# A change to a kernel

A Trainium2 kernel in raw Bass. Each change is traced through the code before it is run; then its result is given, and at the end why.

## The inputs

The reference program's inputs, by name, type and shape:

~~~text
x: float32 [32, 56, 56, 128]
L0_conv_norm1_g: float32 [128]
L0_conv_norm1_b: float32 [128]
L0_conv_qkv_w: float32 [384, 128]
L0_conv_qkv_b: float32 [384]
L0_conv_rel_pos_table: float32 [169, 16]
L0_conv_proj_w: float32 [128, 128]
L0_conv_proj_b: float32 [128]
L0_conv_norm2_g: float32 [128]
L0_conv_norm2_b: float32 [128]
L0_conv_fc1_w: float32 [512, 128]
L0_conv_fc1_b: float32 [512]
L0_conv_fc2_w: float32 [128, 512]
L0_conv_fc2_b: float32 [128]
~~~

## The kernel

This version passes the check below. Parts that the changes do not touch are left out, as marked.

~~~python
from contextlib import ExitStack
import numpy as np
import concourse.bass as bass
from concourse import mybir
F32 = mybir.dt.float32
F16 = mybir.dt.float16
ALU = mybir.AluOpType
ACT = mybir.ActivationFunctionType
AX_X = mybir.AxisListType.X
B, H, W, C = 32, 56, 56, 128
WS, SS = 7, 3
NH = 16
HD = C // NH
HID = 4 * C
CH = HID // C
NW = W // WS
WT = WS * WS
BT = NW * WT
NU = NW // 2
TP = 2 * W
PAIRS_OF_IMAGES = B // 2
BANDS = H // WS
STEPS = BANDS * PAIRS_OF_IMAGES
EDGE = (BANDS - 1) * PAIRS_OF_IMAGES
HB = NH // 2
NG, NR = 4, 4
GQ, EQ = 4, 4
HP = 64
MAX_ROW = 3
MASK_ROWS = 2 * WT
BIAS_ROWS = MASK_ROWS + 8
KP = HP + WT
VC = 32
EPS = 1e-5
HALVES = ((0, 4), (4, 7))
FC2_PARTS = ((0, 3), (3, 7))
HT = WS * TP // 2
W_SCALE = 64.0
LOW_SCALE = 2048.0
def swin_block_kernel(nc, x, wqT, wkT, wvT, wvpT, wpT, w1T, w2T, cols, rows, table_k, table_q, ident, eye,
                      mxq_fixed, own_rows, parts, classes_k, classes_q, spread, out):
    xr = x.rearrange("b h w c -> (b h) w c")
    outr = out.rearrange("b h w c -> (b h) w c")
    ctx = ExitStack()
    def sb(name, shape, dt=F32):
        return ctx.enter_context(nc.sbuf_tensor(name, shape, dt))
    def sem(name):
        return ctx.enter_context(nc.semaphore(name))
    with ctx:
        w_p = sb("w_p", [C, C])
        wq_hi, wq_lo, wk_hi, wk_lo, wv_hi, wv_lo = (
            sb(n, [C, C], F16) for n in ("wq_hi", "wq_lo", "wk_hi", "wk_lo", "wv_hi", "wv_lo"))
        w1_hi, w1_lo = (sb(n, [C, HID], F16) for n in ("w1_hi", "w1_lo"))
        w2_hi, w2_lo = (sb(n, [C, CH, C], F16) for n in ("w2_hi", "w2_lo"))
        col = sb("col", [C, 7 + CH])
        G1, B1, G2, B2, BQ, BK, BV, BF = range(8)
        proj_b = sb("proj_b", [TP, C])
        fc2_b = sb("fc2_b", [TP, C])
        idn = sb("idn", [C, C])
        eye_k = sb("eye_k", [C, 4, 2, HP], F16)
        own = sb("own", [C, 2])
        is_part = sb("is_part", [C, 2])
        bias = sb("bias", [C, 2, HB * WT], F16)
        scrap = sb("scrap", [1, 1])
        half = sb("half", [TP, WS])
        x_in = sb("x_in", [TP, WS, C])
        st1, st2 = sb("st1", [TP, WS, 6]), sb("st2", [TP, WS, 6])
        mv1, mv2 = sb("mv1", [TP, WS, 2]), sb("mv2", [TP, WS, 2])
        ve1, ve2 = sb("ve1", [TP, WS]), sb("ve2", [TP, WS])
        rs1, rs2 = sb("rs1", [TP, WS]), sb("rs2", [TP, WS])
        mr1, mr2 = sb("mr1", [TP, WS]), sb("mr2", [TP, WS])
        nm1, nm2 = sb("nm1", [TP, WS]), sb("nm2", [TP, WS])
        z1, z2 = x_in, sb("z2", [TP, WS, C])
        yT_hi, yT_lo = ([sb(f"{n}{e}", [C, NW, 2, HP], F16) for e in range(2)] for n in ("yT_hi", "yT_lo"))
        q_hi, q_lo, k_hi, k_lo = (sb(n, [C, NW, 2, WT], F16) for n in ("q_hi", "q_lo", "k_hi", "k_lo"))
        mx_q = [sb(f"mx_q{e}", [C, GQ, 2 * BT], F16) for e in range(2)]
        mx_k = sb("mx_k", [C, GQ, EQ, 2 * BT], F16)
        st_q = [sb(f"st_q{e}", [C, EQ, GQ, 2 * BT], F16) for e in range(2)]
        st_k = [sb(f"st_k{e}", [C, GQ, 2 * BT], F16) for e in range(2)]
        neg_max = sb("neg_max", [C, EQ, NG, NW])
        neg_maxT = sb("neg_maxT", [C, 2, WT], F16)
        v_own = sb("v_own", [C, NW, NH, VC])
        probs = sb("probs", [C, 4, NH * WT])
        pv_sb = sb("pv_sb", [C, NG, BT])
        oT_raw = sb("oT_raw", [C, 2, BT])
        sums = sb("sums", [C, 2, WT])
        r_hi, r_lo = (sb(n, [C, 2, WT], F16) for n in ("r_hi", "r_lo"))
        r_rows = sb("r_rows", [2 * NH, NW, 2 * WT], F16)
# ... lines 89 to 102 left out
        strips_k, strips_q = (nc.dram_tensor(n, [WS, NH, (2 * WS - 1) * WS], F32, kind="Internal").ap()
                              for n in ("strips_k", "strips_q"))
        ps = ctx.enter_context(nc.psum_tensor("ps", [C, 8, 512], F32))
        def tokens_of(bank):
            return ps[:, bank:bank + 2, :].rearrange("p b (i c) -> p (b i) c", c=C)
        maxT_ps = ps[:, 6, NG * 2 * WT:NG * 2 * WT + KP]
        bp_ps, sums_ps = ps[0:TP, 6, 0:C], ps[:, 7, 2 * C:4 * C]
        (s_w, s_const, s_x, s_st1, s_ln1, s_ve1, s_rs1, s_mr1, s_nm1, s_z1, s_t1, s_qk, s_hi, s_lo,
         s_v, s_vown, s_mx_dma, s_rows, s_max, s_maxT, s_negT, s_st_dma, s_neg_dma, s_st, s_exp, s_pv,
         s_pv_sb, s_o_dma, s_sum_dma, s_rsum, s_r_hi, s_r_rest, s_r_lo, s_rr_dma, s_spread, s_oT, s_proj,
# ... lines 113 to 128 left out
        N_MX, N_ST, N_NEG, N_O, N_SUM, N_RR = (16 * k for k in (5, 15, 4, 2, 2, 2))
        def v_place(im, b):
            rows_ = slice(HP * im, HP * im + WT)
            return v_own[rows_, 4 * b:4 * b + 4, :, :].rearrange("p w h (d s) -> p w h d s", s=4)[:, :, :, :, im]
        def v_made(im, b):
            rows_ = slice(HP * im, HP * im + WT)
            return ps[rows_, 7 - b, :].rearrange("p (w h d) -> p w h d", w=4, h=NH)
        def exists(n):
            return 0 <= n < STEPS
        def past(n, k):
            return n > k
        def loads(n, edge):
            return 64 * (n + 1) - 32 * EDGE if edge else 32 * (n + 1)
        def band_dmas(eng, dram, tile, n, edge, store, signal):
            for im in range(2):
                if edge:
                    base = (n - EDGE) * (2 * H) + im * H
                    pieces = ((base + H - WS + SS, 0, WS - SS), (base, WS - SS, SS))
                else:
                    base = (n % PAIRS_OF_IMAGES) * (2 * H) + (n // PAIRS_OF_IMAGES) * WS + SS + im * H
                    pieces = ((base, 0, WS),)
                for row, i0, k in pieces:
                    d = dram[bass.ds(row, k), :, :].rearrange("r w c -> w r c")
                    s = tile[W * im:W * im + W, i0:i0 + k, :]
                    eng.dma_start(d if store else s, s if store else d).then_inc(signal, 16)
        def turns(body):
            for t in range(-2, STEPS + 3):
                body(t, lambda n: n >= EDGE, lambda k: (t + k) % 2)
        N_W, N_CONST = 10, 7
        block = ctx.enter_context(nc.Block())
        @block.sync
        def _(sp):
            for strips, table in ((strips_k, table_k), (strips_q, table_q)):
                lines = table.rearrange("h (a b) -> (h a) b", b=2 * WS - 1)
                for j in range(WS):
                    sp.dma_start(strips[j].rearrange("h (a b) -> (h a) b", b=WS),
                                 lines[:, WS - 1 - j:2 * WS - 1 - j]).then_inc(s_bd1, 16)
            for dst, src in ((w_q, wqT), (w_k, wkT), (w_v, wvT), (w_vp, wvpT), (w_p, wpT), (w_1, w1T), (col, cols)):
                sp.dma_start(dst[:, :], src).then_inc(s_w, 16)
            sp.dma_start(w_2[:, :, :], w2T.rearrange("(a p) n -> p a n", p=C)).then_inc(s_w, 16)
            sp.dma_start(proj_b[:, :], rows[0:1, :].to_broadcast([TP, C])).then_inc(s_w, 16)
            sp.dma_start(fc2_b[:, :], rows[1:2, :].to_broadcast([TP, C])).then_inc(s_w, 16)
            sp.wait_ge(s_bd1, 16 * 2 * WS)
            sp.wait_ge(s_zero, 1)
            for i in range(WS):
                span = slice((WS - 1 - i) * WS, (WS - 1 - i) * WS + WT)
                for copy in range(2):
                    r = copy * WT + WS * i
# ... lines 177 to 180 left out
            r = 32 * (WS // 3) + 1 + WS % 3
            sp.dma_start(bias_q[r:r + 4 * 8:4, :, :], classes_k).then_inc(s_bd2, 16)
            def neg(n, heads, par):
                for e in heads:
                    row = 32 * e + MAX_ROW
                    sp.dma_start(st_q[par][row:row + 1, e, :, :].rearrange("p g c -> p (g c)"),
                                 neg_maxT[32 * e:32 * (e + 1), :, :]).then_inc(s_neg_dma, 16)
            def body(t, edge, odd):
                n = t - 1
                if exists(n):
                    if past(n, 0):
                        sp.wait_ge(s_r_lo, n)
                    sp.wait_ge(s_pv_sb, NU * (n + 1))
                    for im in range(2):
                        sp.dma_start(sums[:, im, :], pv_sb[2 + im:C:32, :, :]).then_inc(s_sum_dma, 16)
                n = t - 1
                if exists(n):
                    if past(n, 0):
                        sp.wait_ge(s_oT, n)
                    for im in range(2):
                        sp.dma_start(oT_raw[:, im, :], pv_sb[im:C:4, :, :]).then_inc(s_o_dma, 16)
                n = t
                if exists(n):
                    sp.wait_ge(s_negT, n + 1)
                    neg(n, (0, 1), odd(0))
                n = t - 1
                if exists(n):
                    if past(n, 0):
                        sp.wait_ge(s_spread, n)
                    sp.wait_ge(s_r_lo, n + 1)
                    for k, r_part in enumerate((r_hi, r_lo)):
# ... lines 212 to 214 left out
                if exists(n):
                    neg(n, (2, 3), odd(0))
                n = t + 1
                if exists(n):
                    if past(n, 0):
                        sp.wait_ge(s_rows, NW * n)
                    else:
# ... lines 222 to 228 left out
                    sp.wait_ge(s_hi, 2 * n + 2)
                    sp.dma_start(mx_q[edge(n)][0:C:4, :, :],
                                 q_hi[:, :, :, :].rearrange("c w m q -> c (w m q)")).then_inc(s_mx_dma, 16)
                n = t - 3
                if exists(n):
                    sp.wait_ge(s_fin, 2 * (n + 1))
                    band_dmas(sp, outr, y_out, n, edge(n), True, s_stored)
                n = t + 1
                if exists(n):
                    if past(n, 1):
                        sp.wait_ge(s_st, NW * (n - 1))
                    if past(n, 0):
                        sp.wait_ge(s_st_dma, N_ST * n)
                    sp.wait_ge(s_lo, 2 * (n + 1))
                    for term, (qq, kk) in enumerate(((q_hi, k_hi), (q_hi, k_lo), (q_lo, k_hi))):
                        sp.dma_start(st_k[odd(1)][term:C:4, :, :],
                                     kk[:, :, :, :].rearrange("c w m q -> c (w m q)")).then_inc(s_st_dma, 16)
                        for e in range(EQ):
                            sp.dma_start(st_q[odd(1)][32 * e + term:32 * (e + 1):4, e, :, :],
                                         qq[32 * e:32 * (e + 1), :, :, :].rearrange("c w m q -> c (w m q)")
                                         ).then_inc(s_st_dma, 16)
                n = t
                if exists(n):
                    if past(n, 0):
                        sp.wait_ge(s_x1, 2 * n)
                    band_dmas(sp, xr, x_res, n, edge(n), False, s_xres_dma)
            turns(body)
            sp.wait_ge(s_stored, loads(STEPS - 1, True))
        @block.gpsimd
        def _(pool):
            band_dmas(pool, xr, x_in, 0, False, False, s_x)
            for dst, src in ((idn, ident), (own, own_rows), (is_part, parts), (sel, spread)):
                pool.dma_start(dst[:, :], src).then_inc(s_const, 16)
            pool.dma_start(eye_k[:, :, :, :], eye).then_inc(s_const, 16)
            for e in range(2):
                pool.dma_start(mx_q[e][:, :, :], mxq_fixed[e]).then_inc(s_const, 16)
            nc.gpsimd.memset(half[:, :], -0.5)
            for e in range(2):
                nc.gpsimd.memset(st_q[e][:, :, :, :], 0.0)
                nc.gpsimd.memset(yT_hi[e][:, :, :, :], 0.0)
                nc.gpsimd.memset(yT_lo[e][:, :, :, :], 0.0)
                last = nc.gpsimd.memset(st_k[e][:, :, :], 1.0)
            last.then_inc(s_initp, 1)
            def norm(n, s_mom, mv, ve, s_ve, rs, s_rs, mr, s_mr, nm, s_nm, src, z, s_free, s_z):
                pool.wait_ge(s_mom, n + 1)
                nc.gpsimd.tensor_scalar(ve[:, :], mv[:, :, 1], 1.0, EPS, ALU.mult, ALU.add).then_inc(s_ve, 1)
                pool.wait_ge(s_ve, n + 1)
                nc.gpsimd.tensor_tensor(rs[:, :], ve[:, :], half[:, :], ALU.pow).then_inc(s_rs, 1)
                pool.wait_ge(s_rs, n + 1)
                nc.gpsimd.tensor_tensor(mr[:, :], mv[:, :, 0], rs[:, :], ALU.mult).then_inc(s_mr, 1)
                pool.wait_ge(s_mr, n + 1)
                nc.gpsimd.tensor_scalar(nm[:, :], mr[:, :], -1.0, 0.0, ALU.mult, ALU.add).then_inc(s_nm, 1)
                pool.wait_ge(s_nm, n + 1)
                if past(n, 0):
                    pool.wait_ge(s_free, n)
                for i in range(WS):
                    last = nc.gpsimd.tensor_scalar(z[:, i, :], src[:, i, :], rs[:, i:i + 1], nm[:, i:i + 1],
                                                   ALU.mult, ALU.add)
                last.then_inc(s_z, 1)
            def body(t, edge, odd):
                n = t - 1
                if exists(n):
                    if n == 0:
                        pool.wait_ge(s_w, 16 * N_W)
                        pool.wait_ge(s_init, 2)
                    pool.wait_ge(s_xres_dma, loads(n, edge(n)))
                    nc.gpsimd.tensor_tensor(x_res[:, :, :], x_res[:, :, :],
                                            proj_b[:, :].unsqueeze(1).to_broadcast([TP, WS, C]),
                                            ALU.add).then_inc(s_xres, 1)
                n = t + 2
                if exists(n) and n != 0:
                    pool.wait_ge(s_t1, n)
                    band_dmas(pool, xr, x_in, n, edge(n), False, s_x)
                n = t - 1
                if exists(n):
                    pool.wait_ge(s_rsum, n + 1)
                    if past(n, 0):
                        pool.wait_ge(s_rr_dma, N_RR * n)
                    nc.gpsimd.tensor_scalar(r_hi[:, :, :], sums[:, :, :], 1.0, 0.0,
                                            ALU.mult, ALU.add).then_inc(s_r_hi, 1)
                    pool.wait_ge(s_r_hi, n + 1)
                    nc.gpsimd.tensor_tensor(sums[:, :, :], sums[:, :, :], r_hi[:, :, :],
                                            ALU.subtract).then_inc(s_r_rest, 1)
                    pool.wait_ge(s_r_rest, n + 1)
                    nc.gpsimd.tensor_scalar(r_lo[:, :, :], sums[:, :, :], LOW_SCALE, 0.0,
                                            ALU.mult, ALU.add).then_inc(s_r_lo, 1)
                n = t - 2
                if exists(n):
                    if past(n, 0):
                        pool.wait_ge(s_fin, 2 * n)
                    nc.gpsimd.tensor_tensor(x1_b[:, :, :], x1[:, :, :],
                                            fc2_b[:, :].unsqueeze(1).to_broadcast([TP, WS, C]),
                                            ALU.add).then_inc(s_x1b, 1)
                n = t - 2
                if exists(n):
                    for c in range(CH):
                        pool.wait_ge(s_hid_hi, CH * n + c + 1)
                        nc.gpsimd.tensor_tensor(hid_lo[:, c, :], hid[:, c, :], hid_hi[:, c, :],
                                                ALU.subtract).then_inc(s_hid_lo, 1)
                n = t + 2
                if exists(n):
                    norm(n, s_ln1, mv1, ve1, s_ve1, rs1, s_rs1, mr1, s_mr1, nm1, s_nm1, x_in, z1, s_t1, s_z1)
                n = t - 1
                if exists(n):
                    norm(n, s_ln2, mv2, ve2, s_ve2, rs2, s_rs2, mr2, s_mr2, nm2, s_nm2, x1, z2, s_t2, s_z2)
            turns(body)
        @block.scalar
        def _(act):
            act.wait_ge(s_w, 16 * N_W)
            nc.scalar.mul(w_q, w_q, HD ** -0.5).then_inc(s_inita, 1)
            nc.scalar.mul(col[:, BQ:BQ + 1], col[:, BQ:BQ + 1], HD ** -0.5).then_inc(s_inita, 1)
            act.wait_ge(s_inita, 2)
            def load_table(function):
                nc.scalar.activation(scrap[:, :], col[0:1, 0:1], function)
            def exp_pair(n, w):
                if w >= 4 or past(n, 0):
                    act.wait_ge(s_pv, NU * n + w // 2 - 1)
                act.wait_ge(s_st, NW * n + w + 1)
                if w < CH and exists(n - 2):
                    act.wait_ge(s_hid_lo, CH * (n - 2) + w + 1)
                b = 2 + 2 * (w % 2)
                nc.scalar.activation(probs[0:KP, w % 4, :].rearrange("p (b c) -> p b c", b=2),
                                     ps[0:KP, b:b + 2, 0:HB * WT], ACT.Exp).then_inc(s_exp, 1)
            def copy_pv(n, u):
                act.wait_ge(s_pv, NU * n + u + 1)
                if u == 0 and past(n, 0):
                    act.wait_ge(s_o_dma, N_O * n)
                    act.wait_ge(s_sum_dma, N_SUM * n)
                nc.scalar.activation(pv_sb[:, :, 2 * u * WT:2 * (u + 1) * WT],
                                     ps[:, 6, 0:NG * 2 * WT].rearrange("p (g q) -> p g q", g=NG),
                                     ACT.Copy).then_inc(s_pv_sb, 1)
            def gelu(n, c):
                act.wait_ge(s_fc1, CH * n + c + 1)
                bank = 2 + 2 * (c % 2)
                nc.scalar.activation(hid[:, c, :].rearrange("p (b q) -> p b q", b=2), ps[:, bank:bank + 2, 0:HT],
                                     ACT.Gelu, bias=col[:, BF + c:BF + c + 1], scale=1 / W_SCALE).then_inc(s_gelu, 1)
            def body(t, edge, odd):
                if exists(t - 1):
                    copy_pv(t - 1, NU - 1)
                n = t - 2
                if exists(n):
                    act.wait_ge(s_t2, n + 1)
                    if past(n, 0):
                        act.wait_ge(s_fc1, CH * n)
                    nc.scalar.activation(h_hi[:, :].rearrange("p (i c) -> p i c", c=TP),
                                         tokens_of(2)[:, 0:WS, 0:TP], ACT.Copy).then_inc(s_h_hi, 1)
                n = t + 1
                if exists(n):
                    act.wait_ge(s_t1, n + 1)
                    if past(n, 1):
                        act.wait_ge(s_v, 2 * (n - 1))
                    else:
                        act.wait_ge(s_initp, 1)
                    src = tokens_of(0)[:, 0:WS, 0:TP].rearrange("p i (m c) -> p i m c", m=2)
                    dst = yT_hi[odd(1)][:, :, :, 0:WT].rearrange("p w m (i j) -> p w m i j", i=WS)
                    last_w = NW - 1
                    kept = WS - SS
                    def put(o, a):
                        return nc.scalar.activation(o, a, ACT.Copy)
# ... lines 388 to 399 left out
                if exists(n):
                    if past(n, 0):
                        act.wait_ge(s_mx_dma, N_MX * n)
                        act.wait_ge(s_st_dma, N_ST * n)
# ... lines 404 to 414 left out
                if exists(n):
                    if past(n, 0):
                        act.wait_ge(s_pv, NU * n)
                    else:
# ... lines 419 to 422 left out
                if exists(t):
                    for w in range(NW):
                        exp_pair(t, w)
                        if w == 0:
                            nc.scalar.activation(v_place(0, 1), v_made(0, 1), ACT.Copy).then_inc(s_vown_b, 1)
                        if w % 2 == 0 and w > 0:
                            copy_pv(t, w // 2 - 1)
            turns(body)
        @block.vector
        def _(dve):
            steps = [0]
            def then(ins):
                steps[0] += 1
                ins.then_inc(s_bt, 1)
                dve.wait_ge(s_bt, steps[0])
            def stats(src, st, rows_):
                for i in range(*rows_):
                    last = nc.vector.bn_stats(st[:, i, :], src[:, i, :])
                return last
            def aggregate(n, st, s_st_, mv, s_mv):
                dve.wait_ge(s_st_, n + 1)
                for i in range(WS):
                    last = nc.vector.bn_aggr(mv[:, i, :], st[:, i, :])
                last.then_inc(s_mv, 1)
            def norm1(n, edge):
                dve.wait_ge(s_x, loads(n, edge(n)))
                if past(n, 0):
                    dve.wait_ge(s_z1, n)
                stats(x_in, st1, (0, WS)).then_inc(s_st1, 1)
                aggregate(n, st1, s_st1, mv1, s_ln1)
            nc.vector.memset(hid[:, 0:2, :], 0.0).then_inc(s_zero, 1)
            norm1(0, lambda n: False)
            nc.vector.memset(bv_wide, 0.0)
            nc.vector.memset(ps[:, 0:2, :], 0.0)
            then(nc.vector.memset(v_own[:, :, :, :], 0.0))
            dve.wait_ge(s_const, 16 * N_CONST)
            dve.wait_ge(s_w, 16 * N_W)
            for im in range(2):
                nc.vector.tensor_copy(v_own[0:KP, :, :, 2 + im].rearrange("p w h -> p (w h)"),
                                      own[0:KP, im:im + 1].to_broadcast([KP, NW * NH]))
            dve.wait_ge(s_inita, 2)
            dve.wait_ge(s_w_split, 1)
            then(nc.vector.tensor_tensor(col[:, BQ:BQ + 3], col[:, BQ:BQ + 3], sums_ps[:, C:C + 3], ALU.add))
            for ww, w_hi, w_lo in ((w_q, wq_hi, wq_lo), (w_k, wk_hi, wk_lo), (w_v, wv_hi, wv_lo)):
                then(nc.vector.tensor_scalar(ww, ww, col[:, G1:G1 + 1], None, ALU.mult))
                then(nc.vector.tensor_copy(w_hi[:, :], ww))
                then(nc.vector.tensor_tensor(w_lo[:, :], ww, w_hi[:, :], ALU.subtract))
# ... lines 470 to 488 left out
            nc.vector.tensor_copy(part_lo[:, 0:1], own[:, 0:1]).then_inc(s_init, 2)
            def finish(n, p, edge):
                i0, i1 = FC2_PARTS[p]
                if p == 1:
                    dve.wait_ge(s_x1b, n + 1)
                    if past(n, 0):
                        dve.wait_ge(s_stored, loads(n - 1, edge(n) and edge(n - 1)))
                dve.wait_ge(s_fc2, 2 * n + 2 - p)
                nc.vector.scalar_tensor_tensor(
                    y_out[:, i0:i1, :], ps[0:TP, 7, 0:(i1 - i0) * C].rearrange("p (i c) -> p i c", c=C),
                    1 / W_SCALE, x1_b[:, i0:i1, :], ALU.mult, ALU.add).then_inc(s_fin, 1)
            def hid_high(n, c):
                dve.wait_ge(s_gelu, CH * n + c + 1)
                if c == 0 and past(n, 0):
                    dve.wait_ge(s_fc2, 2 * n)
                nc.vector.tensor_copy(hid_hi[:, c, :], hid[:, c, :]).then_inc(s_hid_hi, 1)
            def row_maxima(n, w):
                dve.wait_ge(s_rows, NW * n + w + 1)
                if w == 0 and past(n, 0):
                    dve.wait_ge(s_maxT, n)
                nc.vector.tensor_reduce(
                    neg_max[0:KP, :, :, w].rearrange("p e g -> p g e"),
                    ps[0:KP, 0:2, :].rearrange("p b (g c) -> p (b g) c", g=2)[:, :, 0:EQ * WT].rearrange(
                        "p g (e k) -> p g e k", k=WT),
                    AX_X, ALU.max, negate=True).then_inc(s_max, 1)
            def body(t, edge, odd):
                n = t - 2
                if exists(n):
                    dve.wait_ge(s_h_hi, n + 1)
                    high, low = (v[:, :].rearrange("p (i c) -> p i c", c=TP) for v in (h_hi, h_lo))
                    nc.vector.tensor_tensor(low, tokens_of(2)[:, 0:WS, 0:TP], high, ALU.subtract).then_inc(s_h_lo, 1)
                n = t
                if exists(n):
                    dve.wait_ge(s_maxT, n + 1)
                    if past(n, 0):
                        dve.wait_ge(s_neg_dma, N_NEG * n)
                    for im in range(2):
# ... lines 526 to 528 left out
                if exists(n):
                    dve.wait_ge(s_y_hi, n + 1)
                    src = tokens_of(0)[:, 0:WS, 0:TP].rearrange("p i (m c) -> p i m c", m=2)
                    high, low = (y[odd(1)][:, :, :, 0:WT].rearrange("p w m (i j) -> p w m i j", i=WS)
                                 for y in (yT_hi, yT_lo))
                    last_w, kept = NW - 1, WS - SS
                    for im in range(2):
                        nc.vector.tensor_tensor(low[:, 0:last_w, im, :, :].rearrange("p w i j -> p i w j"),
                                                src[:, :, im, SS:SS + last_w * WS].rearrange("p i (w j) -> p i w j", j=WS),
                                                high[:, 0:last_w, im, :, :].rearrange("p w i j -> p i w j"), ALU.subtract)
                    for j0, j1, c0 in ((0, kept, W - kept), (kept, WS, 0)):
                        last = nc.vector.tensor_tensor(low[:, last_w, :, :, j0:j1].rearrange("p m i j -> p i m j"),
                                                       src[:, :, :, c0:c0 + j1 - j0],
                                                       high[:, last_w, :, :, j0:j1].rearrange("p m i j -> p i m j"),
                                                       ALU.subtract)
                    last.then_inc(s_y_lo, 1)
                n = t - 1
                if exists(n):
                    dve.wait_ge(s_sum_dma, N_SUM * (n + 1))
                    nc.vector.reciprocal(sums[:, :, :], sums[:, :, :]).then_inc(s_rsum, 1)
                if exists(t - 3):
                    finish(t - 3, 0, edge)
                n = t + 2
                if exists(n) and n != 0:
                    norm1(n, edge)
                if exists(t - 2):
                    hid_high(t - 2, 0)
                    hid_high(t - 2, 1)
                n = t + 1
                if exists(n):
                    for j, (hi, lo, bank, b) in enumerate(((k_hi, k_lo, 0, BK), (q_hi, q_lo, 6, BQ))):
                        dve.wait_ge(s_hi, 2 * n + j + 1)
                        for im in range(2):
                            last = nc.vector.scalar_tensor_tensor(
                                lo[:, :, im, :], ps[:, bank + im, 0:BT].rearrange("p (w q) -> p w q", w=NW),
                                col[:, b:b + 1], hi[:, :, im, :], ALU.add, ALU.subtract)
                        last.then_inc(s_lo, 1)
                n = t - 1
                if exists(n):
                    dve.wait_ge(s_o_dma, N_O * (n + 1))
                    dve.wait_ge(s_spread, n + 1)
                    if past(n, 0):
                        dve.wait_ge(s_proj, 2 * n)
                    dst = oT[:, :, :].rearrange("p i (m c) -> p i m c", m=2)
                    a = oT_raw[:, :, :].rearrange("p m (w i j) -> p m w i j", w=NW, i=WS)
                    r = tokens_of(0)[:, :, 0:2 * WT].rearrange("p w (m i j) -> p m w i j", m=2, i=WS)
                    last_w, kept = NW - 1, WS - SS
                    def div(o, a_, r_):
                        return nc.vector.tensor_tensor(o, a_, r_, ALU.mult)
# ... lines 578 to 589 left out
                if exists(n):
                    if past(n, 0):
                        dve.wait_ge(s_pv, NU * n)
                    dve.wait_ge(s_v, 2 * n + 1)
                    nc.vector.tensor_copy(v_place(0, 0), v_made(0, 0)).then_inc(s_vown, 1)
                n = t - 1
                if exists(n):
                    dve.wait_ge(s_xres, n + 1)
                    if past(n, 0):
                        dve.wait_ge(s_x1b, n)
                    for p, (i0, i1) in enumerate(HALVES):
                        dve.wait_ge(s_proj, 2 * n + p + 1)
                        nc.vector.tensor_tensor(x1[:, i0:i1, :], tokens_of(0)[0:TP, i0:i1, :], x_res[:, i0:i1, :],
                                                ALU.add).then_inc(s_x1, 1)
                    dve.wait_ge(s_x1, 2 * (n + 1))
                for w in range(NW):
                    if exists(t + 1):
                        row_maxima(t + 1, w)
                    n = t - 1
                    if exists(n):
                        if w in (0, 1):
                            stats(x1, st2, (2 * w, 2 * w + 2))
                        if w == 2:
                            stats(x1, st2, (4, WS)).then_inc(s_st2, 1)
                        if w == 3:
                            aggregate(n, st2, s_st2, mv2, s_ln2)
                if exists(t - 2):
                    finish(t - 2, 1, edge)
            turns(body)
        @block.tensor
        def _(pe):
            mm = nc.tensor.matmul
            pe.wait_ge(s_w, 16 * N_W)
            pe.wait_ge(s_const, 16 * N_CONST)
            for c in range(CH):
                mm(sums_ps[:, c:c + 1], w_1[:, c * C:(c + 1) * C], col[:, B2:B2 + 1],
                   start=True, stop=True)
            pe.wait_ge(s_inita, 2)
            for c, ww in enumerate((w_q, w_k, w_vp)):
                last = mm(sums_ps[:, C + c:C + c + 1], ww, col[:, B1:B1 + 1], start=True, stop=True)
            last.then_inc(s_w_split, 1)
            pe.wait_ge(s_bv, 1)
            mm(bp_ps, bv_wide[:, :], w_p[:, :], start=True, stop=True).then_inc(s_bp_mm, 1)
            pe.wait_ge(s_inita, 2)
            pe.wait_ge(s_init, 2)
            def group(im, bank, g, step):
                first = (g % 2) * step
                return ps[HP * im:HP * im + WT, bank + g // 2, first:first + EQ * WT].rearrange("p (e q) -> p e q", e=EQ)
            def max_logits(n, w, edge):
                if w == 0:
                    pe.wait_ge(s_mx_dma, N_MX * (n + 1))
                    if past(n, 1):
                        pe.wait_ge(s_x1, 2 * (n - 1))
                    else:
# ... lines 644 to 646 left out
                for g in range(GQ):
                    for im in range(2):
                        span = slice((2 * w + im) * WT, (2 * w + im + 1) * WT)
                        last = mm(group(im, 0, g, 256), mx_q[edge(n)][:, g, span], mx_k[:, g, :, span],
                                  start=True, stop=True)
                last.then_inc(s_rows, 1)
            def max_transposed(n):
                pe.wait_ge(s_max, NW * (n + 1))
                if past(n, 0):
                    pe.wait_ge(s_pv_sb, NU * n)
                nc.tensor.transpose(maxT_ps[:, 0:KP], neg_max[0:KP, :, :, :].rearrange("p e g w -> p (e g w)"),
                                    idn[0:KP, 0:KP]).then_inc(s_maxT, 1)
            def logits(n, w, edge, par):
                if w == 0:
                    pe.wait_ge(s_st_dma, N_ST * (n + 1))
                    pe.wait_ge(s_neg_dma, N_NEG * (n + 1))
                    if past(n, 1):
                        pe.wait_ge(s_gelu, CH * (n - 1) - 1)
                    elif n == 1:
                        pe.wait_ge(s_exp, NW - 1)
                elif w == 1:
                    if past(n, 1):
                        pe.wait_ge(s_gelu, CH * (n - 1))
                    elif n == 1:
                        pe.wait_ge(s_exp, NW)
                else:
                    pe.wait_ge(s_exp, NW * n + w - 1)
                kind = 2 * edge(n) + (w == NW - 1)
                bank = 2 + 2 * (w % 2)
                for b in range(2):
                    for im in range(2):
                        mm(ps[HP * im:HP * (im + 1), bank + b, 0:HB * WT], eye_k[0:BIAS_ROWS, kind, im, :],
                           bias[0:BIAS_ROWS, b, :], start=True, stop=False)
                    for g in (2 * b, 2 * b + 1):
                        for im in range(2):
                            span = slice((2 * w + im) * WT, (2 * w + im + 1) * WT)
                            last = mm(group(im, bank, g, EQ * WT), st_k[par][:, g, span], st_q[par][:, :, g, span],
                                      start=False, stop=(g % 2 == 1))
                last.then_inc(s_st, 1)
            def pv(n, u):
# ... lines 687 to 699 left out
            def fc1(n, c):
                if c == 0:
                    pe.wait_ge(s_h_lo, n + 1)
                elif c == 1 and exists(n + 1):
                    pe.wait_ge(s_exp, NW * (n + 2))
                elif c > 1:
# ... lines 706 to 712 left out
            def fc2(n, p, i):
                first, end = FC2_PARTS[p]
                if i == first and p == 1:
                    pe.wait_ge(s_hid_hi, CH * (n + 1))
                    if exists(n + 2):
                        pe.wait_ge(s_vown, n + 3)
                        pe.wait_ge(s_vown_b, 3 * (n + 2) + 1)
                    elif n > 0:
                        pe.wait_ge(s_fin, 2 * n)
                if i == first and p == 0:
                    pe.wait_ge(s_fin, 2 * n + 1)
                row = ps[0:TP, 7, (i - first) * C:(i - first + 1) * C]
                for c in range(CH):
                    for w_part in (w2_hi, w2_lo):
                        mm(row, hid_hi[:, c, i * TP:(i + 1) * TP], w_part[:, c, :],
                           start=(c == 0 and w_part is w2_hi), stop=False)
                for c in range(CH):
                    if i == first and p == 1:
                        pe.wait_ge(s_hid_lo, CH * n + c + 1)
                    last = mm(row, hid_lo[:, c, i * TP:(i + 1) * TP], w2_hi[:, c, :], start=False, stop=(c == CH - 1))
                if i == end - 1:
                    last.then_inc(s_fc2, 1)
            def body(t, edge, odd):
# ... lines 736 to 738 left out
                if exists(n):
                    pe.wait_ge(s_z2, n + 1)
                    if exists(t - 1):
                        pe.wait_ge(s_exp, NW * t - 1)
                    else:
                        pe.wait_ge(s_gelu, CH * n)
                    for i in range(WS):
                        last = nc.tensor.transpose(tokens_of(2)[:, i, 0:TP], z2[:, i, :], idn[0:TP, 0:TP])
                    last.then_inc(s_t2, 1)
                n = t + 1
                if exists(n):
                    pe.wait_ge(s_z1, n + 1)
                    if past(n, 0):
                        pe.wait_ge(s_max, NW * n)
                    for i in range(WS):
                        last = nc.tensor.transpose(tokens_of(0)[:, i, 0:TP], z1[:, i, :], idn[0:TP, 0:TP])
                    last.then_inc(s_t1, 1)
                if exists(t):
                    max_transposed(t)
                if exists(t - 3):
                    for i in range(*FC2_PARTS[0]):
                        fc2(t - 3, 0, i)
                if exists(t - 2):
                    fc1(t - 2, 0)
                    fc1(t - 2, 1)
                n = t + 1
                if exists(n):
                    pe.wait_ge(s_y_lo, n + 1)
                    high, low = ([y[odd(1)][:, :, im, 0:WT] for im in range(2)] for y in (yT_hi, yT_lo))
                    for w_hi, w_lo, bank in ((wk_hi, wk_lo, 0), (wq_hi, wq_lo, 6)):
                        if bank == 6 and exists(t):
                            pe.wait_ge(s_negT, t + 1)
                        if bank == 6 and exists(t - 3):
                            pe.wait_ge(s_fin, 2 * (t - 3) + 2)
                        for k, (ww, yy) in enumerate(((w_hi, high), (w_hi, low), (w_lo, high))):
# ... lines 774 to 780 left out
                if exists(n):
# ... lines 782 to 786 left out
                    for b in range(2):
                        last = mm(tokens_of(0)[:, 4 * b:4 * b + 4, 0:2 * WT], sel[:, :], r_rows[:, 4 * b:4 * b + 4, :],
                                  start=True, stop=True)
                    last.then_inc(s_spread, 1)
                n = t
                if exists(n):
# ... lines 793 to 798 left out
                    for b in range(2):
                        for w in range(4 * b, 4 * b + 4):
                            for part, (yy, ww) in enumerate(((yT_hi, wv_hi), (yT_lo, wv_hi), (yT_hi, wv_lo))):
                                last = mm(ps[:, 7 - b, (w % 4) * C:(w % 4 + 1) * C],
                                          yy[odd(0)][:, w, :, :].rearrange("p m q -> p (m q)"), ww[:, :],
                                          start=(part == 0), stop=(part == 2))
                        last.then_inc(s_v, 1)
                n = t - 1
                if exists(n):
                    pe.wait_ge(s_oT, n + 1)
                    for i0, i1 in HALVES:
                        for i in range(i0, i1):
                            last = mm(tokens_of(0)[0:TP, i, :], oT[:, i, :], w_p[:, :], start=True, stop=True)
                        last.then_inc(s_proj, 1)
                for w in range(NW):
                    if exists(t):
                        logits(t, w, edge, odd(0))
                        if w % 2 == 0 and w > 0:
                            pv(t, w // 2 - 1)
                    if exists(t - 2) and w % 2:
                        fc2(t - 2, 1, FC2_PARTS[1][0] + w // 2)
                    if exists(t + 1):
                        max_logits(t + 1, w, edge)
            turns(body)
def kernel(**inputs):
# ... lines 824 to 835 left out
    of_kind = (slice(0, 0), slice(0, 2), slice(2, 4), slice(4, 8))
    place = lambda i, j: (8 * (i // 3) + j) * 4 + 1 + i % 3
    mxq_fixed = np.zeros((2, C, GQ, NW, 2, WT), np.float16)
    mxq_fixed[:, place(i, j)] = np.eye(WT, dtype=np.float16)[None, :, None, None, None, :]
    eye = np.zeros((C, 4, 2, HP), np.float16)
    eye[0:2 * WT, :, :, 0:WT] = np.tile(np.eye(WT, dtype=np.float16), (2, 1))[:, None, None, :]
# ... lines 842 to 873 left out
    aps = [nc.dram_tensor(f"in_{k}", list(v.shape), mybir.dt.from_np(v.dtype), kind="ExternalInput").ap()
           for k, v in arrays.items()]
    out = nc.dram_tensor("out_y", [B, H, W, C], F32, kind="ExternalOutput").ap()
# ... lines 877 to 880 left out
~~~

## The check

Each version is built for the chip and then run in the instruction-level simulator with its race detector on. The run must end, and the outputs must be finite and agree with the reference within bounds. A version can fail by a data race, a semaphore race, a deadlock, NaN or inf, wrong values, a read of memory that it has not written, or a refusal by the build. The simulator fills memory that was never written with NaN and refuses most reads of bytes that still belong to an earlier tile.

## Change 1, to the kernel above

~~~diff
--- before.py
+++ after.py
@@ -63,14 +63,14 @@
         bias = sb("bias", [C, 2, HB * WT], F16)
         scrap = sb("scrap", [1, 1])
         half = sb("half", [TP, WS])
-        x_in = sb("x_in", [TP, WS, C])
+        x_in = [sb(f"x_in{e}", [TP, WS, C]) for e in range(2)]
         st1, st2 = sb("st1", [TP, WS, 6]), sb("st2", [TP, WS, 6])
         mv1, mv2 = sb("mv1", [TP, WS, 2]), sb("mv2", [TP, WS, 2])
         ve1, ve2 = sb("ve1", [TP, WS]), sb("ve2", [TP, WS])
         rs1, rs2 = sb("rs1", [TP, WS]), sb("rs2", [TP, WS])
         mr1, mr2 = sb("mr1", [TP, WS]), sb("mr2", [TP, WS])
         nm1, nm2 = sb("nm1", [TP, WS]), sb("nm2", [TP, WS])
-        z1, z2 = x_in, sb("z2", [TP, WS, C])
+        z2 = sb("z2", [TP, WS, C])
         yT_hi, yT_lo = ([sb(f"{n}{e}", [C, NW, 2, HP], F16) for e in range(2)] for n in ("yT_hi", "yT_lo"))
         q_hi, q_lo, k_hi, k_lo = (sb(n, [C, NW, 2, WT], F16) for n in ("q_hi", "q_lo", "k_hi", "k_lo"))
         mx_q = [sb(f"mx_q{e}", [C, GQ, 2 * BT], F16) for e in range(2)]
@@ -158,6 +158,7 @@
         block = ctx.enter_context(nc.Block())
         @block.sync
         def _(sp):
+            band_dmas(sp, xr, x_in[0], 0, False, False, s_x)
             for strips, table in ((strips_k, table_k), (strips_q, table_q)):
                 lines = table.rearrange("h (a b) -> (h a) b", b=2 * WS - 1)
                 for j in range(WS):
@@ -193,6 +194,12 @@
                     sp.wait_ge(s_pv_sb, NU * (n + 1))
                     for im in range(2):
                         sp.dma_start(sums[:, im, :], pv_sb[2 + im:C:32, :, :]).then_inc(s_sum_dma, 16)
+                n = t + 3
+                if exists(n):
+                    sp.wait_ge(s_st1, n)
+                    if past(n, 1):
+                        sp.wait_ge(s_t1, n - 1)
+                    band_dmas(sp, xr, x_in[odd(3)], n, edge(n), False, s_x)
                 n = t - 1
                 if exists(n):
                     if past(n, 0):
@@ -256,7 +263,6 @@
             sp.wait_ge(s_stored, loads(STEPS - 1, True))
         @block.gpsimd
         def _(pool):
-            band_dmas(pool, xr, x_in, 0, False, False, s_x)
             for dst, src in ((idn, ident), (own, own_rows), (is_part, parts), (sel, spread)):
                 pool.dma_start(dst[:, :], src).then_inc(s_const, 16)
             pool.dma_start(eye_k[:, :, :, :], eye).then_inc(s_const, 16)
@@ -295,12 +301,6 @@
                     nc.gpsimd.tensor_tensor(x_res[:, :, :], x_res[:, :, :],
                                             proj_b[:, :].unsqueeze(1).to_broadcast([TP, WS, C]),
                                             ALU.add).then_inc(s_xres, 1)
-                n = t + 2
-                if exists(n) and n != 0:
-                    pool.wait_ge(s_t1, n)
-                    band_dmas(pool, xr, x_in, n, edge(n), False, s_x)
-                n = t - 1
-                if exists(n):
                     pool.wait_ge(s_rsum, n + 1)
                     if past(n, 0):
                         pool.wait_ge(s_rr_dma, N_RR * n)
@@ -327,7 +327,7 @@
                                                 ALU.subtract).then_inc(s_hid_lo, 1)
                 n = t + 2
                 if exists(n):
-                    norm(n, s_ln1, mv1, ve1, s_ve1, rs1, s_rs1, mr1, s_mr1, nm1, s_nm1, x_in, z1, s_t1, s_z1)
+                    norm(n, s_ln1, mv1, ve1, s_ve1, rs1, s_rs1, mr1, s_mr1, nm1, s_nm1, x_in[odd(2)], x_in[odd(2)], s_t1, s_z1)
                 n = t - 1
                 if exists(n):
                     norm(n, s_ln2, mv2, ve2, s_ve2, rs2, s_rs2, mr2, s_mr2, nm2, s_nm2, x1, z2, s_t2, s_z2)
@@ -444,14 +444,14 @@
                 for i in range(WS):
                     last = nc.vector.bn_aggr(mv[:, i, :], st[:, i, :])
                 last.then_inc(s_mv, 1)
-            def norm1(n, edge):
-                dve.wait_ge(s_x, loads(n, edge(n)))
+            def moments1(n):
                 if past(n, 0):
                     dve.wait_ge(s_z1, n)
-                stats(x_in, st1, (0, WS)).then_inc(s_st1, 1)
                 aggregate(n, st1, s_st1, mv1, s_ln1)
             nc.vector.memset(hid[:, 0:2, :], 0.0).then_inc(s_zero, 1)
-            norm1(0, lambda n: False)
+            dve.wait_ge(s_x, loads(0, False))
+            stats(x_in[0], st1, (0, WS)).then_inc(s_st1, 1)
+            moments1(0)
             nc.vector.memset(bv_wide, 0.0)
             nc.vector.memset(ps[:, 0:2, :], 0.0)
             then(nc.vector.memset(v_own[:, :, :, :], 0.0))
@@ -548,9 +548,6 @@
                     nc.vector.reciprocal(sums[:, :, :], sums[:, :, :]).then_inc(s_rsum, 1)
                 if exists(t - 3):
                     finish(t - 3, 0, edge)
-                n = t + 2
-                if exists(n) and n != 0:
-                    norm1(n, edge)
                 if exists(t - 2):
                     hid_high(t - 2, 0)
                     hid_high(t - 2, 1)
@@ -613,8 +610,19 @@
                             stats(x1, st2, (4, WS)).then_inc(s_st2, 1)
                         if w == 3:
                             aggregate(n, st2, s_st2, mv2, s_ln2)
+                    n = t + 3
+                    if exists(n):
+                        if w == 4:
+                            dve.wait_ge(s_x, loads(n, edge(n)))
+                            stats(x_in[odd(3)], st1, (0, 1))
+                        if w == 5:
+                            stats(x_in[odd(3)], st1, (1, 4))
+                        if w == 6:
+                            stats(x_in[odd(3)], st1, (4, WS)).then_inc(s_st1, 1)
                 if exists(t - 2):
                     finish(t - 2, 1, edge)
+                if exists(t + 3):
+                    moments1(t + 3)
             turns(body)
         @block.tensor
         def _(pe):
@@ -751,7 +759,7 @@
                     if past(n, 0):
                         pe.wait_ge(s_max, NW * n)
                     for i in range(WS):
-                        last = nc.tensor.transpose(tokens_of(0)[:, i, 0:TP], z1[:, i, :], idn[0:TP, 0:TP])
+                        last = nc.tensor.transpose(tokens_of(0)[:, i, 0:TP], x_in[odd(1)][:, i, :], idn[0:TP, 0:TP])
                     last.then_inc(s_t1, 1)
                 if exists(t):
                     max_transposed(t)
~~~

### Trace

1. The hunks in order.
   - `x_in` becomes a list of two `[TP, WS, C]` F32 tiles, and `z1` disappears.
   - The load of image pair 0 moves from the gpsimd queue to the head of the sync queue, still on `s_x`.
   - Sync gains a load of step t+3 into `x_in[odd(3)]`, behind `s_st1` and `s_t1`.
   - Gpsimd loses the load of step t+2, its `s_t1` wait, and one `n = t - 1` header.
   - The gpsimd `norm` call and the PE transpose index `x_in` by parity.
   - Vector replaces `norm1` with `stats` for step t+3 at w = 4, 5, 6, plus `moments1(t + 3)` at the end of the turn. The `norm1` call for step t+2 goes.

2. Indices. `odd(k)` is `(t + k) % 2`.
   - Sync writes step n = t+3 into slot n%2, and the vector stats read the same slot.
   - Gpsimd norm, n = t+2, uses `odd(2)` = n%2. The PE transpose, n = t+1, uses `odd(1)` = n%2.
   - At t = -2, `odd(3)` = 1 for step 1 and `odd(2)` = 0 for step 0. Step 0 was loaded into `x_in[0]`. At t = 124 the last step, 127, uses slot 1.
   - Every step 0 to 127 is loaded and measured exactly once, since t+3 starts at 1 and step 0 sits in the prologue.

3. Is the slot free when it is reloaded? Load n overwrites data of step n-2.
   - It waits on `s_t1, n - 1`, so transposes of steps 0 to n-2 are complete. Transpose n-2 waited on `s_z1`, which follows norm n-2, which followed the moments and stats of n-2.
   - For n = 1 no wait is needed, because slot 1 is fresh. For n = 2 (t = -1) the wait is `s_t1` ≥ 1, the transpose of step 0. For n = 127 it is `s_t1` ≥ 126, the transpose of step 125.
   - All readers and the in-place writer are covered by that wait.

4. Could the two loads in flight mix on `s_x`? The Trainium skill's DMA page warns that two DMAs sharing a semaphore can let a wait pass early.
   - Load n is issued only after `sp.wait_ge(s_st1, n)`, which means stats n-1 are done. Those stats first waited on `s_x` for `loads(n-1)`, so load n-1 has fully landed.
   - Values: `loads(0)` = 32 and `loads(1)` = 64. At EDGE = 7*16 = 112, `loads(111)` = 3584 and `loads(112)` = 64*113 - 3584 = 3648, which is four pieces of 16 more.
   - At most one step is outstanding on `s_x`; closed by the `s_st1` wait.

5. Deadlock on the sync queue. The new wait stands after the `sums` DMA of step t-1 and before the `oT_raw` DMA of step t-1.
   - `s_st1` ≥ t+3 needs stats t+2, in vector turn t-1 at w = 6. That needs load t+2 (sync turn t-1) and row maxima of step t, fed by max logits of step t in PE turn t-1.
   - `s_t1` ≥ t+2 needs the transpose of step t+1, near the start of PE turn t. Its printed waits are `s_z1` ≥ t+2 (gpsimd turn t-1) and `s_max` ≥ NW*(t+1) (vector turn t-1). Ahead of it on PE stand the z2 transposes with `s_z2` and `s_exp` ≥ NW*t - 1, both from turn t-1.
   - None of these needs `oT_raw` of step t-1, or any later sync work of turn t. Gpsimd turn t-1 needs the `sums` DMA of step t-2, from sync turn t-1.
   - Some lines of `body` and `fc1` are left out; the printed ones give no edge back to sync turn t.

6. Deadlock on the vector engine. At w = 4 of turn t it waits for load t+3, whose causes (step 5) lie in vector turn t-1 or PE's early turn t.
   - `moments1(t + 3)` waits `s_z1` ≥ t+3, the norm of step t+2 in gpsimd turn t. That norm needs `s_ln1` ≥ t+3 from `moments1(t+2)` in vector turn t-1, and `s_t1` ≥ t+2.
   - Ahead of it, gpsimd needs `s_rsum` and `s_hid_hi` from earlier in vector turn t, and `s_fin` ≥ 2(t-2), whose `finish` calls for t-3 end early in turn t. Nothing needs the end of vector turn t.
   - First trip, t = -2: stats 1 wait for load 1, which waits `s_st1` ≥ 1 from the prologue. `moments1(1)` waits `s_z1` ≥ 1 from norm 0, released by `moments1(0)`. Trip t = -1: load 2 waits `s_t1` ≥ 1, PE transposing step 0. Last, t = 124: `moments1(127)`, then gpsimd norm 127 at t = 125. No cycle.

7. Is `st1` overwritten while still read? Formerly `stats` came after the `s_z1` wait. Now stats n at turn t follow `aggregate(n-1)` at the end of turn t-1 with no `s_z1` wait between.
   - Both are vector instructions. The Trainium skill's PSUM page calls the vector queue strict FIFO, and its vector page says a next op normally starts only when the pipe empties, though one not held may start earlier.
   - There is also a chain. In turn t vector issues the `yT_lo` subtraction (`s_y_lo`) after that aggregate; PE's q and k projections wait on it; `s_hi` gates sync's copies of `q_hi` into `mx_q`; PE's max logits wait on `s_mx_dma`; `row_maxima(t + 1, 4)` waits on `s_rows`. All of that precedes the stats at w = 4, 5, 6.
   - For t = -2 that chain is absent, but the prologue's `then(...)` waits stand between `moments1(0)` and stats 1. The overwrite comes well after the read.

8. `mv1`, `ve1`, `rs1`, `mr1` and `nm1` stay single. `aggregate(n)` overwrites `mv1` only after `dve.wait_ge(s_z1, n)`, and gpsimd's reads of `mv1` for n-1 precede `s_z1`. The read of `st1` in `aggregate` waits `s_st1` ≥ n+1, so the same-engine read-after-write is covered.

9. Removed gpsimd block. The `s_rsum` block now falls under the first `if exists(n)` with n = t-1, the same value at the same indentation. Gpsimd's first touch of `x_in` in `norm` waits `s_ln1`, which follows the stats and hence `s_x`. The `s_t1` wait lost here reappears on sync for the slot. Norm t+2 and load t+3 touch opposite slots, so their overlap is harmless.

10. Operands and names. The load is the same plain F32 copy on the sync queue that already serves `x_res`, with at most 56 partitions by 7 rows, far below the descriptor limit. `z1` has no printed user left. A left-out use of `x_in[...]` as a tile cannot be excluded, but the printed ones are all converted.

11. Space. Growth is 7*128*4 = 3584 bytes per partition. Part of the allocations (lines 89 to 102) is left out, so no total can be formed. The printed tiles alone come to roughly 170 KiB, so this stays a residual risk.

12. Weighing. No printed line gives a race, a cycle or a wrong slot. The riskiest new access is the sync load of step n into the slot of step n-2, closed by `sp.wait_ge(s_t1, n - 1)`; the shared count is closed by `sp.wait_ge(s_st1, n)`. The remaining doubt is the unseen SBUF total. The forecast is a pass.

Verdict before the run: it passes the check (chance of passing: 83 in 100).

### Result

The version passed the check. It also gave the right result on a Trainium2 chip.

## Why change 1 passed

A near version failed with a semaphore race:

~~~text
SemaphoreRace: SP (I-103) increments semaphore 102:x_loaded from 32 to 48 and is not ordered after DVE (I-22343)'s wait for it >= 32, which can be met by SP (I-52) (incremented it to 16), SP (I-53) (incremented it to 32) and also by SP (I-53) (incremented it to 32) and this update: on hardware the wait may pass after either.
~~~

From that version to this one:

~~~diff
--- before.py
+++ after.py
@@ -197,4 +197,5 @@
                 n = t + 3
                 if exists(n):
+                    sp.wait_ge(s_st1, n)
                     if past(n, 1):
                         sp.wait_ge(s_t1, n - 1)
~~~

The weak place is `s_x`. Loads of consecutive steps now go to two slots but still raise one semaphore, and the slot wait `sp.wait_ge(s_t1, n - 1)` asks only for the transpose of step n-2 and is skipped for n = 1. The line that keeps the count clean is `sp.wait_ge(s_st1, n)`. `s_st1` reaches n only when the stats of step n-1 are complete. Those stats follow `dve.wait_ge(s_x, ...)` for step n-1, so load n-1 has landed before load n is issued.

The near version lacks that one line. For n = 1, `past(n, 1)` is false, so its sync queue had no wait for the stats of step 0 in front of load 1. The printed prologue waits do not help: `s_bd1` counts sync's own DMAs, and `s_zero` is raised by a memset that vector issues before its wait on `s_x`. The message fits: SP I-52 and I-53 take the count to 16 and 32, which is `loads(0, False)` = 32. I-103 takes it from 32 to 48, unordered after the DVE wait for 32. I-52 and I-53 are likely the two pieces of load 0, and I-103 the first piece of load 1. Had I-103's increment come before one of theirs, the wait could have passed with half of step 0 missing.

The deciding rule comes from the message: an increment that a wait is not meant to count, but that could help meet it, must be ordered after that wait or after the increments that the wait counts. The Trainium skill's DMA page agrees: two DMAs in flight on one semaphore can fill each other's count. The message names only this increment; it does not show whether later loads of the near version had the same gap.

The trace in hindsight. Step 4 decided it: it named the danger of two loads sharing `s_x` and closed it with `sp.wait_ge(s_st1, n)`, the very line the near version lacks. Recounting 32, 64, 3584 and 3648, the slots, and the turns in steps 5 and 6 gives the same values.

Step 5 admits left-out lines. Step 6 rests on some too: only `hid_high(t - 2, 0)` and `hid_high(t - 2, 1)` are printed. In step 7, the code that raises `s_hi` is not printed. The build and run settle the open doubts: space in step 11, left-out users of `x_in` in step 10, and a cycle through unseen lines. The printed tiles come to 178000 bytes, about 174 KiB, close to the trace's rough 170.

To carry over. When a load is moved a step ahead into a second buffer but still counts on the same semaphore, check that it is issued only after the wait for the previous load has passed, or after that load's own increments; a wait that frees the slot two steps back does not by itself give that.
